# A change to a kernel

A Trainium2 kernel in raw Bass. Each change is traced through the code before it is run; then its result is given, and at the end why.

## The inputs

From the reference program:

~~~python
kernel_name = 'mk_gps_d1_gnn_r8_c30f04'
~~~

The reference program's inputs, by name, type and shape:

~~~text
x: float32 [1250, 512]
src: int32 [20000]
dst: int32 [20000]
L0_gnn_eps: float32 []
L0_gnn_W1: float32 [512, 1024]
L0_gnn_b1: float32 [1024]
L0_gnn_g1: float32 [1024]
L0_gnn_be1: float32 [1024]
L0_gnn_W2: float32 [1024, 512]
L0_gnn_b2: float32 [512]
L0_gnn_g2: float32 [512]
L0_gnn_be2: float32 [512]
L0_mix_Wq: float32 [512, 512]
L0_mix_bq: float32 [512]
L0_mix_Wk: float32 [512, 512]
L0_mix_bk: float32 [512]
L0_mix_Wv: float32 [512, 512]
L0_mix_bv: float32 [512]
L0_mix_Wp: float32 [512, 512]
L0_mix_bp: float32 [512]
L0_ffn_hash_proj: float32 [4, 512, 64]
L0_ffn_W1: float32 [64, 512, 256]
L0_ffn_W2: float32 [64, 256, 512]
~~~

## The kernel

This version passes the check below. Parts that the changes do not touch are left out, as marked.

~~~python
import concourse.bass as bass
from concourse import mybir
from contextlib import ExitStack
F32 = mybir.dt.float32
I32 = mybir.dt.int32
U32 = mybir.dt.uint32
BF16 = mybir.dt.bfloat16
F16 = mybir.dt.float16
F32R = mybir.dt.float32r
ALU = mybir.AluOpType
ACT = mybir.ActivationFunctionType
AX = mybir.AxisListType
N = 1250
NT = 10
D = 512
# ... lines 16 to 24 left out
NX, NY = 9, 6
CH = [(0, 418), (418, 416), (834, 416)]
NEXP = 64
CAP = 156
def rows(i):
    return min(128, N - 128 * i)
# ... lines 31 to 44 left out
def front_schedule():
# ... lines 46 to 65 left out
        xt = k - (3.0 if i else 1.5)
# ... lines 67 to 116 left out
    at(last + 0.3, "wide")
# ... lines 118 to 120 left out
        at(last + 4.3 + 2.6 * i, "pa", i)
    for t in range(8):
# ... lines 123 to 128 stand in the diff
        for b in banks:
            filled[b] += 1
        plan[key] = [(b, filled[b]) for b in banks]
    mix, nb = 0, 0
    for step in order:
        kind = step[0]
        if kind == "xt":
# ... lines 136 to 154 left out
        elif kind in ("flag", "z"):
            fill(step, 6 if kind == "flag" else (4, 5, 0)[step[1]])
        elif kind == "kvt":
            fill(step, 0)
        elif kind in ("m", "p"):
            fill(step, nb % 8)
            nb += 1
    for t in range(8):
# ... lines 163 to 177 stand in the diff
    for step in expert_order():
        r = step[1]
        fill(step, {"tr": 0, "up": 2, "down": 4, "hid": 6}[step[0]] + r % 2)
    return plan
def expert_order():
    order = [("tr", 0)]
# ... lines 184 to 190 left out
def gnn_mix_moe(nc, x_in, edg_in, chk_in, low_in, w1g, w2g, wqkvp, hp_in, vec_in, brow_in, cst_in, we_in, out):
    xn_d = nc.dram_tensor("xn_rows", [N, D], F32, kind="Internal").ap()
    xx_d = nc.dram_tensor("xx_rows", [N, D], F32, kind="Internal").ap()
    y_d = nc.dram_tensor("y_rows", [2 * N, D], F32, kind="Internal").ap()
    with ExitStack() as ctx:
        def sb(name, shape, dt=F32):
            return ctx.enter_context(nc.sbuf_tensor(name, shape, dt))
        def sem(name):
            return ctx.enter_context(nc.semaphore("s_" + name))
        mm, transpose = nc.tensor.matmul, nc.tensor.transpose
        V, A, G = nc.vector, nc.scalar, nc.gpsimd
# ... lines 202 to 206 left out
        BIG1 = sb("BIG1", [128, SPLIT])
        BIG2 = sb("BIG2", [128, END - SPLIT])
        def big(first, size):
            return BIG1[:, first:first + size] if first < SPLIT else BIG2[:, first - SPLIT:first - SPLIT + size]
# ... lines 211 to 215 left out
        XA = sb("XA", [128, NT, D])
        CST = sb("CST", [128, 743])
        VEC = sb("VEC", [128, 45])
        XG4 = sb("XG4", [128, D])
        KSUM = sb("KSUM", [128, D])
        KVB = sb("KVB", [128, 4, 128])
        KSB = sb("KSB", [128, 4, 128])
# ... lines 223 to 226 left out
        FLAGI = sb("FLAGI", [1, 4], I32)
        EST = sb("EST", [128, 4])
        DC = sb("DC", [128, 2])
        IC = sb("IC", [128, 2], I32)
        ST = sb("ST", [128, NT, 6])
        MV = sb("MV", [128, NT, 2])
        RR = sb("RR", [128, NT])
        NM = sb("NM", [128, NT])
# ... lines 235 to 241 left out
        TRIB = sb("TRIB", [128, 128], BF16)
        ONEB = sb("ONEB", [128, 128], BF16)
        TIDX = sb("TIDX", [128, 32], I32)
        SCIDX = sb("SCIDX", [128, 32], I32)
        PS = ctx.enter_context(nc.psum_tensor("PS", [128, 8, 512], F32))
        IDN = CST[:, 0:128]
        TRI = CST[:, 128:256]
        IOTA = CST[:, 256:544]
# ... lines 250 to 256 stand in the diff
        bv = VEC[:, 41:45]
        XT0, XN0, AT0, QT0, KK0, TM0, RW0, BR0, OH0 = 0, 10000, 20240, 27896, 32896, 34944, 36992, 41088, 42112
# ... lines 259 to 295 left out
        H2 = by(big(XT0, 5000), 4)
        HP = by(big(XT0 + 5000, 1024), 4)
        ZERO = KVB[:, :, :].rearrange("p r e -> p (r e)")
        XNF = XN
        GXW = big(TM0, 512)
        OHW = big(TM0 + 512, 256)
# ... lines 302 to 340 stand in the diff
        HT = TM2[:, 3, :].rearrange("p (s d) -> p s d", s=2)
        XTT = [a[:, :, :].rearrange("p r e -> p (r e)") for a in (KSB, KVB)]
        YS = [RB[:, 0:512], RB[:, 512:1024], *RT5[NX - 4:NX + NY - 6]]
# ... lines 344 to 349 left out
        order = front_schedule()
        plan = bank_plan(order)
        ro = expert_order()
        def at_of(key):
            return plan[key][0]
        full = [sem(f"full{b}") for b in range(8)]
        moved = [sem(f"moved{b}") for b in range(8)]
        sd_row = [sem(f"d_row{i}") for i in range(NT)]
        sd_edg, sd_cst, sd_vec, sd_brow, sd_w1, sd_hp, sd_w2, sd_yz, sd_out = (
            sem("d_" + n) for n in ("edg", "cst", "vec", "brow", "w1", "hp", "w2", "yz", "out"))
        sd_w = {n: sem("d_w" + n) for n in "kvqp"}
        sd_xxs = [sem(f"d_xxs{q}") for q in range(4)]
        sd_we = [sem(f"d_we{q}") for q in range(NR)]
        sd_xg = [sem(f"d_xg{q}") for q in range(NX)]
        sd_ys = [sem(f"d_ys{q}") for q in range(NY)]
        (s_pool, s_key, s_dif, s_oh, s_soa, s_sod, s_koh, s_st, s_sq, s_rr, s_xn, s_xh, s_xl, s_res0, s_kr, s_ke,
         s_phi, s_ksum, s_g, s_ope, s_qr, s_qe, s_q, s_atr, s_agg, s_hth, s_htl, s_qz, s_qzl,
         s_kvt, s_mh) = (
# ... lines 368 to 377 stand in the diff
        ra.update({n: fu[n] for n in ("idx", "row", "dve")})
        M2 = CAP - 64
        EX = big(20240, 2048)
        L2 = big(22288, 20 * M2).rearrange("p (a q) -> p a q", a=20)
        R2F = big(24336, 20 * NEXP).rearrange("p (a e) -> p a e", a=20)
        V2 = big(26384, NEXP)[0:M2, :]
# ... lines 384 to 386 left out
        IT, IS = big(26640, 1)[0:M2, :].bitcast(I32), big(26641, 1)[0:M2, :].bitcast(I32)
# ... lines 388 to 404 left out
        def tensor(pe):
# ... lines 406 to 409 left out
            def bank(key):
                b, use = at_of(key)
                if use > 1:
                    pe.wait_ge(moved[b], use - 1)
                return b, use
# ... lines 415 to 559 left out
            for t in range(8):
                for c, (o, w) in enumerate(CH):
                    b, use = bank(("h1", t, c))
                    if c == 0:
                        pe.wait_ge(s_w1s, t + 1)
                    if t == 0:
                        pe.wait_ge(s_htl, 4 * c + 4)
                    for k in range(4):
                        f = slice(128 * k, 128 * k + 128)
# ... lines 569 to 574 stand in the diff
                    for c, (o, w) in enumerate(CH):
                        b, use = at_of(("h2", t, c))
                        if ks[0] == 0:
                            pe.wait_ge(moved[b], use - 1)
                        for k in ks:
                            if t == 0 and c == 0:
                                pe.wait_ge(s_w2s, k + 1)
                                pe.wait_ge(s_h1s, k + 1)
                            ins = products(PS[:, b, 0:w], W2H[:, k, f], W2L[:, k, f], H1H[k][:, o:o + w], H1L[k][:, o:o + w],
# ... lines 584 to 631 stand in the diff
                mm(PS[:, b, 0:32], LQ[:, j, :], RPH[:, j, :], start=(j == 0), stop=False)
                ins = mm(PS[:, b, 0:32], LQ[:, j, :], RPL[:, j, :], start=False, stop=(j == 19))
            ins.then_inc(full[b], 1)
            b, use = at_of("most")
            pe.wait_ge(moved[b], use - 1)
            pe.wait_ge(s_most, 1)
            transpose(PS[0:1, b, 0:128], EST[:, 3:4], IDN).then_inc(full[b], 1)
            for step in ro:
# ... lines 640 to 642 left out
                if kind == "tr":
                    pe.wait_ge(sd_xg[r % NX], 16 * (r // NX + 1))
                    for k in range(4):
                        ins = transpose(PS[:, b, 128 * k:128 * k + 128], XG[r % NX][:, 128 * k:128 * k + 128], IDN)
                elif kind == "up":
# ... lines 648 to 652 left out
                    for k in range(4):
                        for j in range(2):
                            buf = ring[slot(2 * r + j)]
# ... lines 656 to 675 left out
        def vector(dve):
            done = [0]
            def link(ins):
                done[0] += 1
                ins.then_inc(s_link, 1)
                dve.wait_ge(s_link, done[0])
# ... lines 682 to 866 left out
            def norm(t, s, m, key, buf, gam, bet):
# ... lines 868 to 874 left out
                V.tensor_scalar(m[:, 2:3], m[:, 1:2], 1e-5, None, ALU.add).then_inc(s_nv, 1)
                dve.wait_ge(s_ns, t + 1)
# ... lines 877 to 879 left out
                V.tensor_tensor(m[:, 7:8], bet, m[:, 6:7], ALU.subtract).then_inc(s_nb, 1)
            for t in range(8):
                if t >= 2:
                    dve.wait_ge(s_relu, t - 1)
# ... lines 884 to 889 left out
                V.tensor_tensor(W2L[:, t, :], W2[:, t, :], W2Hf[:, t, :], ALU.subtract).then_inc(s_w2s, 1)
                for q in ([t - 1] if t else []) + ([7] if t == 7 else []):
                    for c, (o, w) in enumerate(CH):
# ... lines 893 to 999 stand in the diff
            dve.wait_ge(moved[b], use)
            V.tensor_copy(FLAGI[0:1, 1:2], FLAG[0:1, 1:2]).then_inc(s_res, 1)
# ... lines 1002 to 1015 left out
            most = dve.value_load(FLAGI[0:1, 1:2], min_val=0, max_val=2 * N)
# ... lines 1017 to 1024 left out
        def scalar(act):
# ... lines 1026 to 1033 left out
            for step in order:
# ... lines 1035 to 1113 left out
                elif kind == "qzh":
# ... lines 1115 to 1117 left out
                    A.copy(QZH[:, r, o:o + w], QT[:, r, o:o + w]).then_inc(s_qz, 1)
                elif kind == "hth":
# ... lines 1120 to 1122 left out
                    A.copy(HTH[:, f, o:o + w], XT[:, f, o:o + w]).then_inc(s_hth, 1)
                elif kind == "mh":
                    r, (b, use) = step[1], at_of(("m", step[1]))
                    act.wait_ge(full[b], use)
                    A.copy(MH[:, r, :], PS[:, b, :]).then_inc(s_mh, 1)
                elif kind == "w1h":
                    t = step[1]
                    if t == 0:
                        act.wait_ge(sd_w1, 16)
                    A.copy(W1H[:, t, :], W1[:, t, :]).then_inc(s_w1h, 1)
            def norm(t, m, buf):
# ... lines 1134 to 1140 stand in the diff
                    act.wait_ge(full[b], use)
                    A.activation(H1[t][:, o:o + w], PS[:, b, 0:w], ACT.Identity, bias=b1[:, t:t + 1]).then_inc(moved[b], 1)
                norm(t, BMV[:, t % 2, :], H1[t])
                for q in ([t - 1] if t else []) + ([7] if t == 7 else []):
                    act.wait_ge(s_relu, q + 1)
# ... lines 1146 to 1148 left out
                    for c, (o, w) in enumerate(CH):
                        A.copy(H1H[q][:, o:o + w], H1[q][:, o:o + w]).then_inc(s_h1h, 1)
            for t in range(4):
                for c, (o, w) in enumerate(CH):
                    b, use = at_of(("h2", t, c))
# ... lines 1154 to 1179 stand in the diff
                if kind == "tr":
                    act.wait_ge(full[b], use)
# ... lines 1182 to 1189 stand in the diff
                    if r >= 2:
                        bh, uh = at_of(("hid", r - 2))
                        act.wait_ge(full[bh], uh)
                    A.activation(HG[:, s, :], PS[:, b, 0:256], ACT.Gelu).then_inc(moved[b], 1)
            end_of_experts(act)
            most = act.value_load(FLAGI[0:1, 1:2], min_val=0, max_val=2 * N)
# ... lines 1196 to 1203 left out
            act.wait_ge(sd_yz, 16 * 20)
            act.wait_ge(sd_out, 16 * NT)
        def gpsimd(pool):
            G.memset(MV[:, :, :], 1.0).then_inc(s_pool, 1)
            G.memset(big(AT0, 6390), 0.0)
            G.memset(EPS[:, :], 1e-5).then_inc(s_pool, 1)
            G.memset(ONEB[:, :], 1.0).then_inc(s_pool, 1)
            G.memset(KVB[:, 0, :], 1.0).then_inc(s_pool, 1)
            for step in order:
                kind = step[0]
                if kind == "phi":
# ... lines 1215 to 1217 left out
                    if i == 0:
                        G.tensor_copy(KSUM[:, :], u).then_inc(s_ksum, 1)
                    else:
                        pool.wait_ge(s_ksum, i)
                        G.tensor_tensor(KSUM[0:n, :], KSUM[0:n, :], u, ALU.add).then_inc(s_ksum, 1)
                elif kind == "wide":
                    pool.wait_ge(s_key, NKEY["flag"])
                    far = pool.value_load(FLAGI[0:1, 0:1], min_val=0, max_val=2000)
                    with pool.If(far >= WIN):
                        wide_pool(pool)
# ... lines 1228 to 1249 stand in the diff
            pool.wait_ge(moved[b], use)
            pool.wait_ge(sd_yz, 16 * 20)
            for r in range(32):
                if r + NX < 32:
# ... lines 1254 to 1260 left out
            most = pool.value_load(FLAGI[0:1, 1:2], min_val=0, max_val=2 * N)
# ... lines 1262 to 1314 left out
            def link(ins):
                n[0] += 1
                ins.then_inc(ra["dve"], 1)
                eng.wait_ge(ra["dve"], n[0])
# ... lines 1319 to 1352 left out
        def wide_pool(eng):
            eng.wait_ge(ra["s"], 16 * NT)
            with eng.Fori(0, ET):
                eng.wait_ge(ra["idx"], 1)
                eng.sem_clear(ra["idx"])
                G.indirect_dma_start(out=GXW, out_offset=None, in_=xn_d[:, :],
                                     in_offset=bass.IndirectOffsetOnAxis(ap=IC[:, 0:1], axis=0)).then_inc(fu["xg"], 16)
# ... lines 1360 to 1385 left out
        def full_dve(eng):
            n = [0]
            def link(ins):
# ... lines 1389 to 1399 stand in the diff
            link(V.tensor_copy(V2, PS[0:M2, 0, 0:NEXP]))
            link(V.tensor_scalar(V3, V2, 1.0, -1.0, ALU.max, ALU.add))
            link(V.tensor_copy(T2, V3))
            link(V.tensor_scalar(T2, T2, 1, None, ALU.arith_shift_right))
            link(V.tensor_scalar(V3, V2, 0.5, 8192.0, ALU.is_lt, ALU.mult))
            link(V.scalar_tensor_tensor(V3, V2, -1.0, V3, ALU.add, ALU.add))
            link(V.tensor_copy(S2, V3))
            eng.sem_clear(fu["dve"])
            with eng.Fori(0, NEXP) as e:
# ... lines 1409 to 1415 left out
                V.tensor_copy(XTT[0][:, :].rearrange("p (k n) -> p k n", k=4)[:, :, 0:M2],
                              PS[:, 0, :].rearrange("p (k n) -> p k n", k=4)[:, :, 0:M2]).then_inc(fu["xc"], 1)
# ... lines 1418 to 1421 left out
        def full_pool(eng):
            with eng.Fori(0, NEXP):
                take(eng, "idx", 1)
                G.indirect_dma_start(out=XG[0][0:M2, :], out_offset=None, in_=xx_d[:, :],
                                     in_offset=bass.IndirectOffsetOnAxis(ap=IT, axis=0)).then_inc(fu["xg"], 16)
# ... lines 1427 to 1470 left out
def constants(np):
# ... lines 1472 to 1475 left out
    c[:, 256:544] = np.arange(288)[None, :]
    c[:, 544:672] = (p[:, None] // 64) == (p[None, :] // 64)
# ... lines 1478 to 1484 stand in the diff
            c[:, 702 + 2 * i + k] = v // 16 * 16
            c[:, 722 + 2 * i + k] = v % 16
    return c
def kernel(**inputs):
# ... lines 1489 to 1510 left out
    brow = np.concatenate([np.broadcast_to(g[k][None, :], (128, D)) for k in ("L0_mix_bk", "L0_mix_bp")],
                          axis=1)
# ... lines 1513 to 1524 left out
    ins, args = {}, []
# ... lines 1526 to 1533 left out
~~~

## The check

Each version is built for the chip and then run in the instruction-level simulator with its race detector on. The run must end, and the outputs must be finite and agree with the reference within bounds. A version can fail by a data race, a semaphore race, a deadlock, NaN or inf, wrong values, a read of memory that it has not written, or a refusal by the build. The simulator fills memory that was never written with NaN and refuses most reads of bytes that still belong to an earlier tile.

## Change 1, to the kernel above

~~~diff
--- before.py
+++ after.py
@@ -123,6 +123,24 @@
         at(last + 4.4 + 2.6 * t, "w1h", t)
         at(last + 5.4 + 2.6 * t, "w1l", t)
     return [step for _, _, step in sorted(due)]
+GROUPS = [(0, 4), (4, 8), (8, NT)]
+ARGMAX = [(0, 6), (6, NT)]
+STATS = [(0, 6), (6, NT)]
+def route_order():
+    order = [("lgp", 0), ("lgp", 1), ("lgp", 2)]
+    for i in range(6):
+        order += [("rt", i), ("lgt", i)] if i < 3 else [("lgp", i), ("lgt", i), ("rt", i)]
+        order += [("lgc", i), ("xac", i), ("sta", i)]
+    order += [("rv", 0), ("am", 0)]
+    for i in (6, 7):
+        order += [("rt", i), ("xac", i)]
+    for i in range(6, NT):
+        order += [("lgp", i), ("lgt", i), ("lgc", i)]
+    order += [("rs", 0), ("sta", 6), ("sta", 7), ("am", 1)] + [("nrm", i) for i in range(4)]
+    for i in (8, 9):
+        order += [("rt", i), ("xac", i)]
+    order += [("pick",), ("nrm", 4), ("nrm", 5), ("sta", 8), ("sta", 9), ("rv", 1), ("rs", 1)]
+    return order + [("nrm", i) for i in range(6, NT)]
 def bank_plan(order):
     filled, plan = [0] * 8, {}
     def fill(key, *banks):
@@ -163,15 +181,16 @@
         for c in range(3):
             fill(("h1", t, c), nb % 8)
             nb += 1
+    keys = []
     for t in range(4):
-        for c in range(3):
-            fill(("h2", t, c), nb % 8)
-            nb += 1
-    for i in range(-2, NT + 3):
-        for key, q in (("rt", i + 2), ("rc", i - 2), ("rb", i - 1)):
-            if 0 <= q < NT:
-                fill((key, q), nb % 8)
-                nb += 1
+        keys += [("h2", t, c) for c in range(3)]
+        keys += [("xat", t - 1, g) for g in range(3)] if t else []
+        keys += ["hpm"] if t == 1 else []
+    keys += [("xat", 3, g) for g in range(3)]
+    keys += [({"lgp": "lg", "rt": "rt"}[step[0]], step[1]) for step in route_order() if step[0] in ("lgp", "rt")]
+    for key in keys:
+        fill(key, nb % 8)
+        nb += 1
     for key in ("below0", "below1", "slots", "most"):
         fill(key, nb % 8)
         nb += 1
@@ -250,7 +269,6 @@
         BD = CST[:, 544:672]
         VAL = CST[:, 672:682]
         AID = CST[:, 682:702]
-        AHI, ALO = CST[:, 702:722], CST[:, 722:742]
         ONE = CST[:, 742:743]
         b1, g1, be1 = VEC[:, 0:8], VEC[:, 8:16], VEC[:, 16:24]
         b2, g2, be2, bq = VEC[:, 24:28], VEC[:, 28:32], VEC[:, 32:36], VEC[:, 36:40]
@@ -302,39 +320,37 @@
         IOTAW = IOTA[:, 0:250]
         TM2 = by(big(40720, 2048), 4)
         RB = big(42768, 1152)
-        MX = RB[:, 0:320].rearrange("p (i h e) -> p i h e", i=NT, h=4)
-        MI = RB[:, 320:640].bitcast(U32).rearrange("p (i h e) -> p i h e", i=NT, h=4)
-        LG = RB[:, 640:1152].rearrange("p (s n) -> p s n", s=2)
-        XX = [TM2[:, 0, :], TM2[:, 1, :], XG4[:, :], KSB[:, :, :].rearrange("p r e -> p (r e)")]
+        XX = [TM2[:, 0, :], XG4[:, :], *(a[:, :, :].rearrange("p r e -> p (r e)") for a in (KSB, KVB))]
         RT = big(XT0, 4608)
-        S1 = big(18312, 1416)
+        LG = big(41232, 2560).rearrange("p (a e) -> p a e", a=4 * NT)
+        WIN1, WIN2 = (big(43792 + 160 * q, 160).rearrange("p (i a b) -> p i a b", i=NT, a=4) for q in range(2))
+        IOTB, REV = big(44112, 32).bitcast(BF16), big(44144, 32).bitcast(BF16)
+        AHL = big(44176, 20).bitcast(BF16)
+        AHI, ALO = AHL[:, 0:20], AHL[:, 20:40]
+        S1 = big(18312, 1928)
         off = [0]
         def scr(n):
             off[0] += n
             return S1[:, off[0] - n:off[0]]
-        SC8 = scr(80).rearrange("p (i e) -> p i e", i=NT)
-        T8 = scr(80).rearrange("p (i e) -> p i e", i=NT)
-        TI = scr(80).bitcast(U32).rearrange("p (i e) -> p i e", i=NT)
-        CAND = scr(40).rearrange("p (i h) -> p i h", i=NT)
-        TOP = scr(20).rearrange("p (i k) -> p i k", i=NT)
-        SEL = scr(20).rearrange("p (i k) -> p i k", i=NT)
-        SELI = scr(20).bitcast(I32)
-        ODD = scr(20)
-        PAIR = scr(20)
-        POS = scr(20).rearrange("p (i k) -> p i k", i=NT)
-        QP = scr(20)
+        IOTAQ = scr(64).bitcast(F16)
+        BEFORE = scr(16).rearrange("p (a b) -> p a b", a=4)
+        SAME = scr(20)
+        MX, IR, RANK = scr(40), scr(40), scr(40)
+        PICK = scr(80).rearrange("p (i k h) -> p i k h", i=NT, k=2)
+        REST = scr(20)
+        SEL = scr(10).bitcast(BF16)
+        SELI, ODDI = scr(20).bitcast(I32), scr(20).bitcast(I32)
+        ODD, SIGN, BASE, PAIR = scr(20), scr(20), scr(20), scr(20)
+        RAW, POSf, QS = scr(20), scr(20), scr(20)
+        QP = scr(10).bitcast(F16)
+        OHS = scr(320).bitcast(BF16).rearrange("p (i e) -> p i e", i=NT)
+        EQB = scr(768).bitcast(BF16).rearrange("p (a e) -> p a e", e=NEXP)
         OHE = RT[:, 0:640].bitcast(BF16).rearrange("p (i k e) -> p i k e", i=NT, k=2)
-        OHS = scr(320).bitcast(BF16).rearrange("p (i e) -> p i e", i=NT)
         PRD = RT[:, 640:1920].rearrange("p (i k e) -> p i k e", i=NT, k=2)
         LQ = RT[:, 1920:3200].bitcast(BF16).rearrange("p (a q) -> p a q", a=20)
-        RP = RT[:, 3200:3520].bitcast(BF16).rearrange("p (a r) -> p a r", a=20)
-        RPH = RT[:, 3520:3840].bitcast(BF16).rearrange("p (a r) -> p a r", a=20)
-        VIDX = RT[:, 3840:3904].rearrange("p (a r) -> p a r", a=2)
-        RPL = scr(320).bitcast(BF16).rearrange("p (a r) -> p a r", a=20)
-        SAME = scr(10).rearrange("p (i k) -> p i k", i=NT)
-        SELf = SEL.rearrange("p i k -> p (i k)")
-        POSf = POS.rearrange("p i k -> p (i k)")
-        EQ = T8.rearrange("p i (k h) -> p i k h", k=2)
+        RP, RPH, RPL = (RT[:, 3200 + 320 * q:3520 + 320 * q].bitcast(BF16).rearrange("p (a r) -> p a r", a=20)
+                        for q in range(3))
+        VIDX = RT[:, 4200:4264].rearrange("p (a r) -> p a r", a=2)
         RT5 = [RT[:, q:q + D] for q in range(0, 4608, D)]
         XG = [TM2[:, 0, :], TM2[:, 1, :], TM2[:, 2, :], XG4[:, :], *RT5[0:NX - 4]]
         HG = S1[:, 900:1412].rearrange("p (s d) -> p s d", s=2)
@@ -368,10 +384,10 @@
             sem(n) for n in ("pool", "key", "dif", "oh", "soa", "sod", "koh", "st", "sq", "rr", "xn", "xh", "xl", "res0",
                              "kr", "ke", "phi", "ksum", "g", "ope", "qr", "qe", "q", "atr",
                              "agg", "hth", "htl", "qz", "qzl", "kvt", "mh"))
-        (s_link, s_w1h, s_w1s, s_w2s, s_nv, s_ns, s_nb, s_relu, s_h1h, s_h1s, s_rb, s_rv, s_rs, s_xx, s_best, s_ohs, s_lq,
+        (s_link, s_w1h, s_w1s, s_w2s, s_nv, s_ns, s_nb, s_relu, s_h1h, s_h1s, s_rv, s_rs, s_nrm, s_nrm2, s_sel, s_par, s_lgz, s_ohs, s_lq,
          s_tidx, s_res, s_most) = (
-            sem(n) for n in ("link", "w1h", "w1s", "w2s", "nv", "ns", "nb", "relu", "h1h", "h1s", "rb", "rv", "rs", "xx",
-                             "best", "ohs", "lq", "tidx", "res", "most"))
+            sem(n) for n in ("link", "w1h", "w1s", "w2s", "nv", "ns", "nb", "relu", "h1h", "h1s", "rv", "rs", "nrm", "nrm2", "sel",
+                             "par", "lgz", "ohs", "lq", "tidx", "res", "most"))
         fu = {n: sem("fu_" + n) for n in
               ("load", "idx", "w", "row", "xt", "xc", "up", "gelu", "down", "yc", "sc", "xg", "ys", "hid", "dve", "tab", "end")}
         ra = {n: sem("ra_" + n) for n in ("one", "sum", "end", "x", "t", "u", "s")}
@@ -569,6 +585,14 @@
                         ins = products(PS[:, b, 0:w], W1H[:, t, f], W1L[:, t, f], HTH[:, k, o:o + w], HTL[:, k, o:o + w],
                                        k == 0, k == 3)
                     ins.then_inc(full[b], 1)
+            def rows_of_x(f):
+                pe.wait_ge(s_res0, NT)
+                for g, (a, e) in enumerate(GROUPS):
+                    b, use = bank(("xat", f, g))
+                    for i in range(a, e):
+                        ins = transpose(PS[:, b, 128 * (i - a):128 * (i - a) + rows(i)], XA[0:rows(i), i, 128 * f:128 * f + 128],
+                                        IDN[0:rows(i), 0:rows(i)])
+                    ins.then_inc(full[b], 1)
             for t in range(4):
                 f = slice(128 * t, 128 * t + 128)
                 for ks in (range(4), range(4, 8)):
@@ -584,48 +608,52 @@
                                            k == 0, k == 7)
                         if ks[0] == 4:
                             ins.then_inc(full[b], 1)
-            for i in range(-2, NT + 3):
-                if i + 2 < NT:
-                    q, n, (b, use) = i + 2, rows(i + 2), at_of(("rt", i + 2))
-                    pe.wait_ge(moved[b], use - 1)
+                if t:
+                    rows_of_x(t - 1)
+                if t == 1:
+                    pe.wait_ge(sd_hp, 16)
+                    pe.wait_ge(s_pool, 6)
+                    b, use = bank("hpm")
                     for k in range(4):
-                        if q == 0:
-                            pe.wait_ge(s_relu, 8 + k + 1)
-                        ins = transpose(PS[0:n, b, 128 * k:128 * k + 128], H2[:, k, 128 * q:128 * q + n], IDN)
+                        ins = mm(PS[:, b, 0:256], XG4[:, 0:128], HP[:, k, :], start=(k == 0), stop=(k == 3))
                     ins.then_inc(full[b], 1)
-                if 0 <= i - 2 < NT:
-                    q, n, (b, use) = i - 2, rows(i - 2), at_of(("rc", i - 2))
-                    xt = TM2[:, 2 + q % 2, :].rearrange("p (k n) -> p k n", k=4)
-                    bx, ux = at_of(("rb", q))
+            rows_of_x(3)
+            for step in route_order():
+                kind = step[0]
+                if kind in ("lgp", "lgt"):
+                    i, n, g = step[1], rows(step[1]), step[1] // 4
+                    if kind == "lgp":
+                        b, use = bank(("lg", i))
+                        bh, uh = at_of("hpm")
+                        pe.wait_ge(moved[bh], uh)
+                    b, use = at_of(("lg", i))
+                    for t in range(3) if kind == "lgp" else (3,):
+                        bx, ux = at_of(("xat", t, g))
+                        pe.wait_ge(moved[bx], ux)
+                        ins = mm(PS[0:n, b, 0:256], H2[:, t, 128 * i:128 * i + n], HP[:, t, :], start=(t == 0), stop=(t == 3))
+                    if kind == "lgt":
+                        ins.then_inc(full[b], 1)
+                elif kind == "rt":
+                    i, n, (b, use) = step[1], rows(step[1]), bank(step)
+                    bx, ux = at_of(("xat", 3, i // 4))
                     pe.wait_ge(moved[bx], ux)
-                    if q == 0:
-                        pe.wait_ge(sd_hp, 16)
-                    pe.wait_ge(moved[b], use - 1)
                     for k in range(4):
-                        ins = mm(PS[0:n, b, 0:256], xt[:, k, 0:n], HP[:, k, :], start=(k == 0), stop=(k == 3))
-                    ins.then_inc(full[b], 1)
-                if 0 <= i - 1 < NT:
-                    q, n, (b, use) = i - 1, rows(i - 1), at_of(("rb", i - 1))
-                    pe.wait_ge(s_xx, q + 1)
-                    pe.wait_ge(moved[b], use - 1)
-                    for k in range(4):
-                        ins = transpose(PS[:, b, 128 * k:128 * k + n], XX[q % 4][0:n, 128 * k:128 * k + 128],
-                                        IDN[0:n, 0:n])
+                        ins = transpose(PS[0:n, b, 128 * k:128 * k + 128], H2[:, k, 128 * i:128 * i + n], IDN)
                     ins.then_inc(full[b], 1)
             pe.wait_ge(s_pool, 3)
             pe.wait_ge(s_ohs, 2)
-            for i in range(NT):
-                b, use = at_of(f"below{i // 5}")
-                o = 64 * (i % 5)
-                if i % 5 == 0:
-                    pe.wait_ge(moved[b], use - 1)
-                for j in range(i):
-                    mm(PS[:, b, o:o + 64], ONEB[:, :], OHS[:, j, :], start=(j == 0), stop=False)
-                ins = mm(PS[:, b, o:o + 64], TRIB[:, :], OHS[:, i, :], start=(i == 0), stop=True)
-                if i % 5 == 4:
-                    ins.then_inc(full[b], 1)
-            b, use = at_of("slots")
-            pe.wait_ge(moved[b], use - 1)
+            b, use = bank("below0")
+            mm(PS[:, b, 0:512], TRIB[:, :], OHS[:, 0:8, :], start=True, stop=False)
+            for q in range(1, 8):
+                ins = mm(PS[:, b, 64 * q:512], ONEB[:, :], OHS[:, 0:8 - q, :], start=False, stop=(q == 7))
+            ins.then_inc(full[b], 1)
+            b, use = bank("below1")
+            mm(PS[:, b, 0:128], TRIB[:, :], OHS[:, 8:10, :], start=True, stop=False)
+            for q in range(1, 9):
+                mm(PS[:, b, 0:128], ONEB[:, :], OHS[:, 8 - q:10 - q, :], start=False, stop=False)
+            mm(PS[:, b, 64:128], ONEB[:, :], OHS[:, 0, :], start=False, stop=True).then_inc(full[b], 1)
+            b, use = bank("slots")
+            pe.wait_ge(s_par, 6)
             for j in range(20):
                 if j % 10 == 0:
                     pe.wait_ge(s_lq, j // 10 + 1)
@@ -893,107 +921,121 @@
                         dve.wait_ge(s_h1h, 3 * q + c + 1)
                         ins = V.tensor_tensor(H1L[q][:, o:o + w], H1[q][:, o:o + w], H1Hf[q][:, o:o + w], ALU.subtract)
                     ins.then_inc(s_h1s, 1)
+            def add_x(f):
+                for g, (a, e) in enumerate(GROUPS):
+                    o, w = 128 * a, min(128 * e, N) - 128 * a
+                    b, use = at_of(("xat", f, g))
+                    dve.wait_ge(full[b], use)
+                    dve.wait_ge(s_relu, 9 + f if f < 3 else 12 + g)
+                    V.tensor_tensor(H2[:, f, o:o + w], H2[:, f, o:o + w], PS[:, b, 0:w], ALU.add).then_inc(moved[b], 1)
+            V.tensor_copy(TRIB[:, :], TRI).then_inc(s_ohs, 1)
+            V.tensor_copy(IOTB, IOTA[:, 0:64])
+            V.tensor_scalar(REV, IOTA[:, 0:64], -1.0, 64.0, ALU.mult, ALU.add)
+            V.tensor_copy(AHL, CST[:, 702:742])
+            V.tensor_copy(IOTAQ[:, 0:64], IOTA[:, 0:64])
+            V.tensor_scalar(IOTAQ[:, 64:128], IOTA[:, 64:128], -1.0, 63.0, ALU.mult, ALU.add)
+            V.tensor_tensor(BEFORE, IOTA[:, 0:4].unsqueeze(1).broadcast_to([128, 4, 4]),
+                            IOTA[:, 0:4].unsqueeze(2).broadcast_to([128, 4, 4]), ALU.is_lt)
+            link(V.memset(SAME, 0.0))
             for t in range(4):
                 if t >= 2:
                     dve.wait_ge(s_relu, 8 + t - 1)
                 norm(8 + t, t % 2, BMV[:, t % 2, :], ("h2", t), H2[:, t, :], g2[:, t:t + 1], be2[:, t:t + 1])
-            V.tensor_copy(TRIB[:, :], TRI).then_inc(s_ohs, 1)
-            link(V.memset(RB[:, 0:640], 0.0))
-            link(V.memset(MV[:, :, :], 1.0))
-            for i in range(-2, NT + 3):
-                a, d = 0 <= i < NT, 0 <= i - 3 < NT
-                if a:
-                    n, (b, use) = rows(i), at_of(("rt", i))
-                    if i == 0:
-                        dve.wait_ge(s_res0, NT)
+                if t:
+                    add_x(t - 1)
+                if t == 1:
+                    b, use = at_of("hpm")
                     dve.wait_ge(full[b], use)
-                    V.tensor_tensor(XA[0:n, i, :], PS[0:n, b, :], XA[0:n, i, :], ALU.add).then_inc(moved[b], 1)
-                if d:
-                    q, m = i - 3, rows(i - 3)
-                    l = [LG[0:m, q % 2, 64 * h:64 * h + 64] for h in range(4)]
-                    bl, ul = at_of(("rc", q))
-                    dve.wait_ge(moved[bl], ul)
-                    for h in range(4):
-                        ins = V.max(MX[0:m, q, h, :], l[h])
-                    ins.then_inc(s_rb, 1)
-                if a:
+                    V.tensor_tensor(HP, HP, PS[:, b, 0:256].unsqueeze(1).broadcast_to([128, 4, 256]),
+                                    ALU.subtract).then_inc(moved[b], 1)
+            V.memset(LG[96:128, 36:40, :], 0.0).then_inc(s_lgz, 1)
+            add_x(3)
+            def pick():
+                mx = MX.rearrange("p (i h) -> p i h", i=NT)
+                other = mx.unsqueeze(2).broadcast_to([128, NT, 4, 4])
+                own = mx.unsqueeze(3).broadcast_to([128, NT, 4, 4])
+                V.tensor_tensor(WIN1, other, own, ALU.is_ge)
+                link(V.tensor_tensor(WIN2, other, own, ALU.is_gt))
+                link(V.tensor_tensor(WIN1, WIN1, BEFORE.unsqueeze(1).broadcast_to([128, NT, 4, 4]), ALU.mult))
+                link(V.tensor_tensor(WIN1, WIN1, WIN2, ALU.max))
+                link(V.tensor_reduce(RANK.unsqueeze(2), WIN1.rearrange("p i a b -> p (i a) b"), AX.X, ALU.add))
+                link(V.tensor_tensor(PICK, RANK.rearrange("p (i h) -> p i h", i=NT).unsqueeze(2).broadcast_to([128, NT, 2, 4]),
+                                     IOTA[:, 0:2].unsqueeze(1).unsqueeze(3).broadcast_to([128, NT, 2, 4]), ALU.is_equal))
+                link(V.tensor_tensor(PICK, PICK, IR.rearrange("p (i h) -> p i h", i=NT).unsqueeze(2).broadcast_to([128, NT, 2, 4]),
+                                     ALU.mult))
+                link(V.tensor_reduce(REST.unsqueeze(2), PICK.rearrange("p i k h -> p (i k) h"), AX.X, ALU.add))
+                V.scalar_tensor_tensor(SEL.rearrange("p (i k) -> p i k", i=NT), REST.rearrange("p (i k) -> p i k", i=NT), -1.0,
+                                       VAL.unsqueeze(2).broadcast_to([128, NT, 2]), ALU.mult, ALU.add).then_inc(s_sel, 1)
+                dve.wait_ge(s_sel, 1)
+                b, use = at_of(("rt", NT - 1))
+                dve.wait_ge(full[b], use)
+                link(V.tensor_tensor(OHE, IOTB.unsqueeze(1).unsqueeze(1).broadcast_to([128, NT, 2, NEXP]),
+                                     SEL.rearrange("p (i k) -> p i k", i=NT).unsqueeze(3).broadcast_to([128, NT, 2, NEXP]),
+                                     ALU.is_equal))
+                V.tensor_tensor(OHS, OHE[:, :, 0, :], OHE[:, :, 1, :], ALU.add).then_inc(s_ohs, 1)
+                link(V.tensor_copy(SELI, SEL))
+                V.tensor_scalar(ODDI, SELI, 1, None, ALU.bitwise_and).then_inc(s_sel, 1)
+                dve.wait_ge(s_sel, 2)
+                V.tensor_scalar(SELI, SELI, 1, None, ALU.arith_shift_right).then_inc(s_sel, 1)
+                pairs = SEL.rearrange("p (i k) -> p i k", i=NT)
+                V.tensor_tensor(SAME.rearrange("p (i k) -> p i k", i=NT)[:, :, 1:2], pairs[:, :, 0:1], pairs[:, :, 1:2],
+                                ALU.is_equal).then_inc(s_sel, 1)
+                dve.wait_ge(s_sel, 3)
+                link(V.tensor_copy(PAIR, SELI))
+                V.tensor_tensor(RP, IOTA[:, 0:32].unsqueeze(1).broadcast_to([128, 20, 32]),
+                                PAIR.unsqueeze(2).broadcast_to([128, 20, 32]), ALU.is_equal).then_inc(s_sel, 1)
+            for step in route_order():
+                kind = step[0]
+                if kind == "am":
+                    a, e = ARGMAX[step[1]]
+                    m = slice(4 * a, 4 * e)
+                    b, use = at_of(("lg", e - 1))
                     dve.wait_ge(moved[b], use)
-                    V.bn_stats(ST[0:n, i, :], XA[0:n, i, :]).then_inc(s_st, 1)
-                if d:
-                    dve.wait_ge(s_rb, q + 1)
-                    for h in range(2):
-                        V.max_index(MI[0:m, q, h, :], MX[0:m, q, h, :], l[h])
-                if a:
-                    dve.wait_ge(s_st, NT + i + 1)
-                    link(V.bn_aggr(MV[0:n, i, :], ST[0:n, i, :]))
-                if d:
-                    V.max_index(MI[0:m, q, 2, :], MX[0:m, q, 2, :], l[2])
-                if a:
-                    V.tensor_scalar(RR[:, i:i + 1], MV[:, i, 1:2], 1e-5, None, ALU.add).then_inc(s_rv, 1)
-                if d:
-                    V.max_index(MI[0:m, q, 3, :], MX[0:m, q, 3, :], l[3]).then_inc(s_best, 1)
-                if 0 <= i - 1 < NT:
-                    q, n = i - 1, rows(i - 1)
-                    dve.wait_ge(s_rs, q + 1)
-                    link(V.reciprocal(RR[:, q:q + 1], RR[:, q:q + 1]))
-                    if q >= 4:
-                        bx, ux = at_of(("rb", q - 4))
-                        dve.wait_ge(full[bx], ux)
-                        dve.wait_ge(sd_xxs[q % 4], 16 * (q // 4))
-                    V.tensor_scalar(XX[q % 4][0:n, :], XA[0:n, q, :], MV[0:n, q, 0:1], RR[0:n, q:q + 1], ALU.subtract,
-                                    ALU.mult).then_inc(s_xx, 1)
-            dve.wait_ge(s_best, NT)
-            link(V.memset(SC8[:, :, 4:8], -3.0e38))
-            link(V.tensor_copy(SC8[:, :, 0:4], MX[:, :, :, 0]))
-            link(V.tensor_copy(CAND, MI[:, :, :, 0]))
-            for i in range(NT):
-                ins = V.max(T8[:, i, :], SC8[:, i, :])
-            link(ins)
-            for i in range(NT):
-                ins = V.max_index(TI[:, i, :], T8[:, i, :], SC8[:, i, :])
-            link(ins)
-            link(V.tensor_copy(TOP, TI[:, :, 0:2]))
-            link(V.tensor_tensor(EQ, IOTA[:, 0:4].unsqueeze(1).unsqueeze(1).broadcast_to([128, NT, 2, 4]),
-                                 TOP.unsqueeze(3).broadcast_to([128, NT, 2, 4]), ALU.is_equal))
-            link(V.tensor_tensor(EQ, EQ, CAND.unsqueeze(2).broadcast_to([128, NT, 2, 4]), ALU.mult))
-            link(V.tensor_reduce(SELf.unsqueeze(2), EQ.rearrange("p i k h -> p (i k) h"), AX.X, ALU.add))
-            link(V.scalar_tensor_tensor(SEL, VAL.unsqueeze(2).broadcast_to([128, NT, 2]), -1000.0, SEL, ALU.mult, ALU.add))
-            link(V.tensor_tensor(OHE, IOTA[:, 0:NEXP].unsqueeze(1).unsqueeze(1).broadcast_to([128, NT, 2, NEXP]),
-                                 SEL.unsqueeze(3).broadcast_to([128, NT, 2, NEXP]), ALU.is_equal))
-            V.tensor_tensor(OHS, OHE[:, :, 0, :], OHE[:, :, 1, :], ALU.add).then_inc(s_ohs, 1)
-            link(V.tensor_copy(SELI, SELf))
-            link(V.tensor_scalar(PAIR.bitcast(I32), SELI, 1, None, ALU.arith_shift_right))
-            link(V.tensor_copy(PAIR, PAIR.bitcast(I32)))
-            link(V.tensor_tensor(RP, IOTA[:, 0:32].unsqueeze(1).broadcast_to([128, 20, 32]),
-                                 PAIR.unsqueeze(2).broadcast_to([128, 20, 32]), ALU.is_equal))
-            V.tensor_scalar(ODD.bitcast(I32), SELI, 1, None, ALU.bitwise_and)
-            link(V.tensor_tensor(RPH, RP, AHI.unsqueeze(2).broadcast_to([128, 20, 32]), ALU.mult))
-            link(V.tensor_copy(ODD, ODD.bitcast(I32)))
-            link(V.tensor_tensor(RPL, RP, ALO.unsqueeze(2).broadcast_to([128, 20, 32]), ALU.mult))
-            link(V.tensor_tensor(SAME, SEL[:, :, 0:1], SEL[:, :, 1:2], ALU.is_equal))
-            for h in range(2):
-                b, use = at_of(f"below{h}")
-                hs = slice(5 * h, 5 * h + 5)
-                before = PS[:, b, 0:320].rearrange("p (i e) -> p i e", i=5).unsqueeze(2).broadcast_to([128, 5, 2, NEXP])
+                    wide = [128, 4 * (e - a), NEXP]
+                    link(V.tensor_reduce(MX[:, m].unsqueeze(2), LG[:, m, :], AX.X, ALU.max))
+                    eq = EQB[:, 0:4 * (e - a), :]
+                    link(V.tensor_tensor(eq, LG[:, m, :], MX[:, m].unsqueeze(2).broadcast_to(wide), ALU.is_equal))
+                    link(V.tensor_tensor(eq, eq, REV.unsqueeze(1).broadcast_to(wide), ALU.mult))
+                    link(V.tensor_reduce(IR[:, m].unsqueeze(2), eq, AX.X, ALU.max))
+                elif kind == "sta":
+                    i, n, (b, use) = step[1], rows(step[1]), at_of(("rt", step[1]))
+                    dve.wait_ge(moved[b], use)
+                    link(V.bn_stats(ST[0:n, i, :], XA[0:n, i, :]))
+                    V.bn_aggr(MV[0:n, i, :], ST[0:n, i, :]).then_inc(s_st, 1)
+                elif kind == "rv":
+                    a, e = STATS[step[1]]
+                    dve.wait_ge(s_st, NT + e)
+                    V.tensor_scalar(RR[:, a:e], MV[:, a:e, 1], 1e-5, None, ALU.add).then_inc(s_rv, 1)
+                elif kind == "rs":
+                    a, e = STATS[step[1]]
+                    dve.wait_ge(s_rs, step[1] + 1)
+                    link(V.reciprocal(RR[:, a:e], RR[:, a:e]))
+                    V.scalar_tensor_tensor(NM[:, a:e], MV[:, a:e, 0], -1.0, RR[:, a:e], ALU.mult, ALU.mult).then_inc(s_nrm, 1)
+                elif kind == "pick":
+                    pick()
+            for q, (i, e) in enumerate(((0, 8), (8, NT))):
+                b, use = at_of(f"below{q}")
+                before = PS[:, b, 0:64 * (e - i)].rearrange("p (i e) -> p i e", e=NEXP).unsqueeze(2).broadcast_to(
+                    [128, e - i, 2, NEXP])
                 dve.wait_ge(full[b], use)
-                V.tensor_tensor(PRD[:, hs, :, :], OHE[:, hs, :, :], before, ALU.mult).then_inc(moved[b], 1)
+                V.tensor_tensor(PRD[:, i:e, :, :], OHE[:, i:e, :, :], before, ALU.mult).then_inc(moved[b], 1)
                 dve.wait_ge(moved[b], use)
-            link(V.tensor_reduce(POSf.unsqueeze(2), PRD.rearrange("p i k e -> p (i k) e"), AX.X, ALU.add))
-            link(V.tensor_tensor(POS[:, :, 1:2], POS[:, :, 1:2], SAME, ALU.add))
-            link(V.scalar_tensor_tensor(QP, ODD, 64.0, POSf, ALU.mult, ALU.add))
-            link(V.tensor_scalar(ODD, POSf, 64.0, 1000.0, ALU.is_ge, ALU.mult))
-            link(V.tensor_tensor(QP, QP, ODD, ALU.add))
+            link(V.tensor_reduce(RAW.unsqueeze(2), PRD.rearrange("p i k e -> p (i k) e"), AX.X, ALU.add))
+            dve.wait_ge(s_par, 4)
+            link(V.tensor_tensor(QS, RAW, SIGN, ALU.mult))
+            link(V.tensor_tensor(QP, QS, BASE, ALU.add))
             for h in range(2):
                 hs = slice(10 * h, 10 * h + 10)
-                V.tensor_tensor(LQ[:, hs, :], IOTA[:, 0:128].unsqueeze(1).broadcast_to([128, 10, 128]),
+                V.tensor_tensor(LQ[:, hs, :], IOTAQ.unsqueeze(1).broadcast_to([128, 10, 128]),
                                 QP[:, hs].unsqueeze(2).broadcast_to([128, 10, 128]), ALU.is_equal).then_inc(s_lq, 1)
+            link(V.tensor_tensor(POSf, RAW, SAME, ALU.add))
+            V.tensor_reduce(EST[:, 3:4], POSf, AX.X, ALU.max).then_inc(s_most, 1)
             b, use = at_of("slots")
             dve.wait_ge(full[b], use)
-            link(V.tensor_scalar(TIDX[:, :], PS[:, b, 0:32], 1.0, -1.0, ALU.max, ALU.add))
-            V.tensor_scalar(TIDX[:, :], TIDX[:, :], 1, None, ALU.arith_shift_right).then_inc(s_tidx, 1)
             link(V.tensor_scalar(VIDX[:, 1, :], PS[:, b, 0:32], 0.5, 8192.0, ALU.is_lt, ALU.mult))
             V.scalar_tensor_tensor(SCIDX[:, :], PS[:, b, 0:32], -1.0, VIDX[:, 1, :], ALU.add, ALU.add).then_inc(moved[b], 1)
-            V.tensor_reduce(EST[:, 3:4], POSf, AX.X, ALU.max).then_inc(s_most, 1)
+            dve.wait_ge(moved[b], use)
+            V.tensor_scalar(TIDX[:, :], SCIDX[:, :], 1, None, ALU.arith_shift_right).then_inc(s_tidx, 1)
             b, use = at_of("most")
             dve.wait_ge(full[b], use)
             V.tensor_reduce(FLAG[0:1, 1:2], PS[0:1, b, 0:128], AX.X, ALU.max).then_inc(moved[b], 1)
@@ -1134,7 +1176,9 @@
                 act.wait_ge(s_nv, t + 1)
                 A.activation(m[:, 3:4], m[:, 2:3], ACT.Sqrt).then_inc(s_ns, 1)
                 act.wait_ge(s_nb, t + 1)
-                A.activation(buf, buf, ACT.Relu, bias=m[:, 7:8], scale=m[:, 5:6]).then_inc(s_relu, 1)
+                for a, e in GROUPS if t == 11 else [(0, NT)]:
+                    part = buf[:, 128 * a:min(128 * e, N)]
+                    A.activation(part, part, ACT.Relu, bias=m[:, 7:8], scale=m[:, 5:6]).then_inc(s_relu, 1)
             for t in range(8):
                 for c, (o, w) in enumerate(CH):
                     b, use = at_of(("h1", t, c))
@@ -1154,26 +1198,33 @@
                     act.wait_ge(full[b], use)
                     A.activation(H2[:, t, o:o + w], PS[:, b, 0:w], ACT.Identity, bias=b2[:, t:t + 1]).then_inc(moved[b], 1)
                 norm(8 + t, BMV[:, t % 2, :], H2[:, t, :])
-            for i in range(-2, NT + 3):
-                if 0 <= i - 2 < NT:
-                    q, n, (b, use) = i - 2, rows(i - 2), at_of(("rc", i - 2))
+            for step in route_order():
+                kind = step[0]
+                if kind == "lgc":
+                    i, n, (b, use) = step[1], rows(step[1]), at_of(("lg", step[1]))
+                    if i == NT - 1:
+                        act.wait_ge(s_lgz, 1)
                     act.wait_ge(full[b], use)
-                    if q >= 2:
-                        act.wait_ge(s_best, q - 1)
-                    A.copy(LG[0:n, q % 2, :], PS[0:n, b, 0:256]).then_inc(moved[b], 1)
-                if 0 <= i < NT:
-                    act.wait_ge(s_rv, i + 1)
-                    A.activation(RR[:, i:i + 1], RR[:, i:i + 1], ACT.Sqrt).then_inc(s_rs, 1)
-                if 0 <= i - 1 < NT:
-                    q, n, (b, use) = i - 1, rows(i - 1), at_of(("rb", i - 1))
-                    xt = TM2[:, 2 + q % 2, :].rearrange("p (k n) -> p k n", k=4)
-                    act.wait_ge(s_xx, q + 1)
-                    act.dma_start(xx_d[128 * q:128 * q + n, :], XX[q % 4][0:n, :]).then_inc(sd_xxs[q % 4], 16)
+                    A.copy(LG[0:n, 4 * i:4 * i + 4, :].rearrange("p h e -> p (h e)"), PS[0:n, b, 0:256]).then_inc(moved[b], 1)
+                elif kind == "xac":
+                    i, n, (b, use) = step[1], rows(step[1]), at_of(("rt", step[1]))
                     act.wait_ge(full[b], use)
-                    if q >= 2:
-                        bc, uc = at_of(("rc", q - 2))
-                        act.wait_ge(full[bc], uc)
-                    A.copy(xt[:, :, 0:n], PS[:, b, :].rearrange("p (k n) -> p k n", k=4)[:, :, 0:n]).then_inc(moved[b], 1)
+                    A.copy(XA[0:n, i, :], PS[0:n, b, :]).then_inc(moved[b], 1)
+                elif kind == "rs":
+                    a, e = STATS[step[1]]
+                    act.wait_ge(s_rv, step[1] + 1)
+                    A.activation(RR[:, a:e], RR[:, a:e], ACT.Sqrt).then_inc(s_rs, 1)
+                elif kind == "nrm":
+                    i, n = step[1], rows(step[1])
+                    if i == 0:
+                        act.wait_ge(sd_yz, 16 * 20)
+                    act.wait_ge(s_nrm, 1 + (i >= STATS[0][1]))
+                    if i >= 4:
+                        act.wait_ge(sd_xxs[i % 4], 16 * (i // 4))
+                    A.activation(XX[i % 4][0:n, :], XA[0:n, i, :], ACT.Identity, bias=NM[0:n, i:i + 1],
+                                 scale=RR[0:n, i:i + 1]).then_inc(s_nrm2, 1)
+                    act.wait_ge(s_nrm2, i + 1)
+                    act.dma_start(xx_d[128 * i:128 * i + n, :], XX[i % 4][0:n, :]).then_inc(sd_xxs[i % 4], 16)
             for step in ro:
                 kind, r, (b, use) = step[0], step[1], at_of(step)
                 s = r % 2
@@ -1182,8 +1233,6 @@
                     if r >= 2:
                         bu, uu = at_of(("up", r - 2))
                         act.wait_ge(full[bu], uu)
-                    else:
-                        act.wait_ge(sd_yz, 16 * 20)
                     A.copy(XTT[s][:, :], PS[:, b, :]).then_inc(moved[b], 1)
                 elif kind == "up":
                     act.wait_ge(full[b], use)
@@ -1228,22 +1277,35 @@
             b, use = at_of(("m", 3))
             pool.wait_ge(full[b], use)
             G.memset(ZERO, 0.0).then_inc(s_pool, 1)
+            G.memset(XG4[:, 0:128], 1.0 / D).then_inc(s_pool, 1)
             def gather_pair(r):
                 G.indirect_dma_start(out=XG[r % NX], out_offset=None, in_=xx_d[:, :],
-                                     in_offset=bass.IndirectOffsetOnAxis(ap=TIDX[:, r:r + 1], axis=0)
-                                     ).then_inc(sd_xg[r % NX], 16)
+                                     in_offset=bass.IndirectOffsetOnAxis(ap=TIDX[:, r:r + 1], axis=0),
+                                     bounds_check=N - 1, oob_is_err=False).then_inc(sd_xg[r % NX], 16)
             def scatter_pair(r):
                 b, use = at_of(("down", r))
                 pool.wait_ge(moved[b], use)
                 G.indirect_dma_start(out=y_d[:, :], out_offset=bass.IndirectOffsetOnAxis(ap=SCIDX[:, r:r + 1], axis=0),
                                      in_=YS[r % NY], in_offset=None, bounds_check=2 * N - 1,
                                      oob_is_err=False).then_inc(sd_ys[r % NY], 16)
+            step = [0]
+            def chain(ins):
+                step[0] += 1
+                ins.then_inc(s_par, 1)
+                pool.wait_ge(s_par, step[0])
+            pool.wait_ge(s_sel, 4)
+            chain(G.tensor_copy(ODD, ODDI))
+            chain(G.tensor_scalar(SIGN, ODD, -2.0, 1.0, ALU.mult, ALU.add))
+            chain(G.tensor_tensor(BASE, SAME, SIGN, ALU.mult))
+            chain(G.tensor_tensor(BASE, BASE, ODD, ALU.subtract))
+            pool.wait_ge(s_sel, 5)
+            chain(G.tensor_tensor(RPH, RP, AHI.unsqueeze(2).broadcast_to([128, 20, 32]), ALU.mult))
+            chain(G.tensor_tensor(RPL, RP, ALO.unsqueeze(2).broadcast_to([128, 20, 32]), ALU.mult))
             pool.wait_ge(s_tidx, 1)
             for sm, value in stored(sd_xxs, NT - 1, 4):
                 pool.wait_ge(sm, value)
-            for key in (("rc", NT - 1), ("rt", NT - 1), "slots"):
-                b, use = at_of(key)
-                pool.wait_ge(full[b], use)
+            b, use = at_of("slots")
+            pool.wait_ge(full[b], use)
             for r in range(NX):
                 gather_pair(r)
             b, use = at_of("slots")
@@ -1389,11 +1451,11 @@
                 n[0] += 1
                 ins.then_inc(fu["dve"], 1)
                 eng.wait_ge(fu["dve"], n[0])
-            link(V.tensor_scalar(QP, POSf, -64.0, None, ALU.add))
+            link(V.tensor_scalar(QS, POSf, -64.0, None, ALU.add))
             link(V.tensor_tensor(L2, IOTA[:, 0:M2].unsqueeze(1).broadcast_to([128, 20, M2]),
-                                 QP.unsqueeze(2).broadcast_to([128, 20, M2]), ALU.is_equal))
+                                 QS.unsqueeze(2).broadcast_to([128, 20, M2]), ALU.is_equal))
             link(V.tensor_tensor(R2F, IOTA[:, 0:NEXP].unsqueeze(1).broadcast_to([128, 20, NEXP]),
-                                 SELf.unsqueeze(2).broadcast_to([128, 20, NEXP]), ALU.is_equal))
+                                 SEL.unsqueeze(2).broadcast_to([128, 20, NEXP]), ALU.is_equal))
             link(V.tensor_tensor(R2F, R2F, AID.unsqueeze(2).broadcast_to([128, 20, NEXP]), ALU.mult))
             V.memset(DC[:, 0:1], 0.0).then_inc(fu["tab"], 1)
             take(eng, "up", 1)
@@ -1478,7 +1540,7 @@
     c[:, 742] = 1
     c[:, 743:871] = p[:, None] % 32 == 16 * (p[None, :] // 64)
     for i in range(NT):
-        c[:, 672 + i] = (128 * i + p) >= N
+        c[:, 672 + i] = 64 - 1000 * ((128 * i + p) >= N)
         for k in range(2):
             v = 2 * (128 * i + p) + k + 1
             c[:, 682 + 2 * i + k] = v
~~~

### Trace

1. Hunks, in order.
- New `GROUPS`, `ARGMAX`, `STATS` and `route_order()`, a shared step list.
- `bank_plan`: keys `rb`/`rc` go; `xat`, `hpm` and `lg` come.
- Constants: `AHI`, `ALO` become bf16 copies; `VAL` becomes 64 or -936.
- Layout: `LG`, `WIN1`, `WIN2`, `IOTB`, `REV`, `AHL`, `S1`, `RT` and `XX` are re-cut.
- Semaphores: `s_nrm`, `s_nrm2`, `s_sel`, `s_par`, `s_lgz` replace `s_rb`, `s_xx`, `s_best`.
- PE: `rows_of_x`, `hpm`, logits straight from `H2`, wide `below` matmuls.
- DVE: `add_x`, batched argmax, `pick`, new slot encoding, `TIDX` from `SCIDX`.
- ACT: split Relu for t=11, logits copy, `XA` copy, normalisation and stores.
- Pool: `XG4` memset, the `s_par` chain, bounded gather.
- Full path: `QS` and bf16 `SEL`.

2. Bank order. Keys run h2 t0, h2 t1, xat0 (3), hpm, h2 t2, xat1, h2 t3, xat2, xat3, then lg/rt in `route_order`. PE issues h2 t, `rows_of_x(t-1)`, then hpm at t=1: the same order. Counting from h2 t0 as 0, h2 t2 is 10..12 and reuses banks of 2, 3, 4, all moved by ACT. xat1 is 13..15 and reuses 5, 6, 7; 6 and 7 are xat0 groups 0 and 1, moved in DVE's `add_x(0)`, which precedes norm(10). h2 t3 (16..18) needs 8 (xat0 group 2) and 9 (hpm), both released before norm(10). xat3 (22..24) needs 14, 15, 16. No cycle.

3. Relu counts. Eight h1 increments, then `s_relu` = 9, 10, 11 for t=8..10 and 12, 13, 14 for the parts of t=11. `9 + f if f < 3 else 12 + g` names exactly those values. Group widths are 512, 512, 226, and PSUM holds 128+98=226 columns in the last. Closed.

4. Could `rt` overwrite or miss part of `H2`? `rt` waits only for `("xat", 3, i//4)`, but `lgp` of the same group, earlier on PE, waited for t=0..2. For rt 6 the group is 1, covered by lgp 4. For rt 8, lgp 8 comes earlier. ACT's `XA` overwrite follows full[rt], and PE completes matmuls in program order, so every xat read of `XA` is over.

5. Router mathematics. `hpm` multiplies `XG4[:, 0:128]` = 1/512 by the four k blocks, giving column means of `HP` on every partition. DVE subtracts them and lgp waits `moved[bh]`. The logits then lack only the positive row factor rstd, which leaves argmax and head ranking unchanged. Writer of `XG4`: Pool's memset, the sixth visible `s_pool` increment (MV, EPS, ONEB, KVB, ZERO, XG4), matching `pe.wait_ge(s_pool, 6)`. Whether left-out Pool lines also increment is not shown.

6. Route streams, deadlock test. ACT: lgc0, xac0, ..., lgc 6..9, rs0, nrm 0..3, xac 8, 9, nrm 4, 5, rs1, nrm 6..9. DVE: sta 0..5, rv0, am0, rs0, sta 6, 7, am1, pick, sta 8, 9, rv1, rs1. ACT rs0 needs `s_rv` 1, issued before am0. `pick` needs full[rt 9], which depends only on bank releases by earlier ACT copies. nrm 6 needs `s_nrm` 2, after rs1. `s_st` reaches NT+6, then NT+10. No cycle, given that `sd_yz` is raised elsewhere; its issuer is left out.

7. Space in `S1`: 64+16+20+120+80+20+10+40+80+60+10+320+768 = 1608 of 1928, ending before 20240. `EQB` is 768 words = 1536 bf16 = 24×64, the larger am batch (4×6). `HG` at 900..1412 overlaps `EQB` (840..1608), but Gelu comes after gathers that wait `s_tidx`, so after am1. `RT`: OHE 0..640, PRD to 1920, LQ to 3200, RP/RPH/RPL to 4160, VIDX 4200..4264, under 4608. High words: LG 41232..43792, WIN to 44112, AHL to 44196. `END` and the owners of 44112..44196 and 18312..18412 during h2 are left out.

8. `H2` and `RT` share words 0..4608. `OHE` is written after `dve.wait_ge(full[b], use)` for rt 9, PE's last read of `H2` (all lgt precede rt 8). Closed.

9. Tile 9 has 98 rows. Are rows 98..127 of `LG` NaN? `V.memset(LG[96:128, 36:40, :], 0.0)` starts at a quadrant, and ACT's lgc 9 waits `s_lgz`. `MV` there keeps Pool's initial 1.0. `SEL` there is -936 minus REST, below zero even after bf16 rounding, so OHE and RP are zero.

10. Argmax. `REV`=64-e, the max over equal entries gives 64-first index, and `SEL`=64-that. Rank counts `b<a` with >= and any b with >, so first wins ties. Each dependent DVE step is linked or waits on `s_sel`, as the Trainium skill's VectorE page requires for a same-engine read after write.

11. `s_sel` order: SEL 1, ODDI 2, shift 3, SAME 4, RP 5. The shift overwrites `SELI` only after wait 2; PAIR reads after wait 3, and the VectorE queue is strict FIFO. Pool waits 4, then 5; each Pool step waits on `s_par`. DVE waits 4 for SIGN and BASE; PE waits 6 for RPH and RPL.

12. Slot code. Even expert: pos+same. Odd: -(pos+same)-1. `IOTAQ` holds 0..63, then -1..-64. Overflow matches nothing. fp16 is exact at these sizes; AHI reaches 2496=156×16, exact in bf16.

13. `below0`: TRIB on blocks 0..7 with start, then ONEB shifted by q=1..7 adds every earlier block. `below1`: q=1..8 gives block 8 blocks 7..0 and block 9 blocks 8..1; the last matmul adds block 0. Only a 64-column slice carries stop; the Trainium skill's PSUM page says last_mm behaves the same as no flag.

14. Empty slots: PS=0 gives SCIDX 8191 and TIDX 4095, past N-1, so the gather skips those rows. Does XG then hold unwritten bytes? XG 0 is XX[0], XG 3 is XX[1], both written on 128 rows; XG 1, 2 lie in LG; RT5[0:5] lies in OHE, PRD and LQ, all fully written. Finite stale rows stay in their own token column, and the scatter skips index 8191.

15. Gather overwrites: `sd_xxs` covers stores from TM2[0] and XG4; full[slots] covers LQ; `s_tidx` covers LG, OHE, PRD. KSB and KVB reuse by `XTT` follows PE's `sd_xg` wait, which follows Pool's store waits. nrm 0 waits `sd_yz` before XX[3]=KVB. Those removed waits are replaced.

16. Weighing. Every visible order closes. The riskiest new access is the bounded gather leaving old rows in `XG`, closed by step 14. What remains is unseen layout: early writes to `S1` and `IOTB`, and other readers of `VAL`. The forecast is a pass.

Verdict before the run: it passes the check (chance of passing: 75 in 100).

### Result

The version passed the check.

## Why change 1 passed

A near version failed with a data race:

~~~text
RaceCondition: Single-core race (core 0)
READ(BIG1) without proper synchronization with prior op WRITE(BIG1) which is DVE instruction #659, but this READ is only synchronized with DVE instructions through #656.
Prior Instruction I-4458 : DVE TensorTensor wait:S[s_relu]>=12 out=[dt.float32@BIG1_set+3750:[[20240, 128], [1, 512]]] in=[dt.float32@BIG1_set+3750:[[20240, 128], [1, 512]], dt.float32@PS_set+2048:[[4096, 128], [1, 512]]] op=AluOpType.add  update:S[s_moved4]++1
[cut]
~~~

From that version to this one:

~~~diff
--- before.py
+++ after.py
@@ -636,4 +636,6 @@
                 elif kind == "rt":
                     i, n, (b, use) = step[1], rows(step[1]), bank(step)
+                    bx, ux = at_of(("xat", 3, i // 4))
+                    pe.wait_ge(moved[bx], ux)
                     for k in range(4):
                         ins = transpose(PS[0:n, b, 128 * k:128 * k + 128], H2[:, k, 128 * i:128 * i + n], IDN)
~~~

The place where this could most easily break is `("rt", 0)`. `route_order()` puts `rt` before `lgt` for i < 3, so PE transposes all four blocks of `H2` for tile 0 before `lgt` 0 has waited for block 3. Of the `xat` adds, the `lgp` steps before `rt` 0 wait only for `("xat", t, g)` with t = 0, 1, 2.

The passing version has `bx, ux = at_of(("xat", 3, i // 4))` and `pe.wait_ge(moved[bx], ux)`. `add_x(3)` raises that semaphore on the add itself.

The near version lacks those two lines. The DVE write in its message is at `BIG1_set+3750`, 512 wide, from PSUM offset 2048, after `s_relu>=12`: block 3 (3×1250), group 0, bank 4. The reader is cut off; it is likely the k = 3 transpose of `rt` 0. In the key order `rt` 0 is 28 and reuses the bank of key 20, `("xat", 2, 1)`. That wait likely explains "only synchronized with DVE instructions through #656", with group 2 of `add_x(2)`, the `LG` memset and the blamed add following.

In the printed order only `rt` 0 needs the line: every later `rt` follows an `lgt` wait for its own group. The rule, that a cross-engine read needs a wait covering the write, comes from the message and the Trainium skill's overview, where engines synchronise only through semaphores.

The trace in hindsight. The forecast was right. Step 4 decided it: it joined the wait on `("xat", 3, i//4)` with the waits of `lgp`, though it did not say that `rt` 0 precedes `lgt` 0, and step 16 named the gather as riskiest.

Step 12 is false in one figure: "AHI reaches 2496=156×16". The constants reach 2560 = 160×16 at i = 9, p = 127, k = 1; 2496 is the top for real tokens. `RP` is zero in those rows, and 2560 is exact in bf16 too. Step 6 is too narrow where it says that full[rt 9] "depends only on bank releases by earlier ACT copies": `rt` 9 also waits for `("xat", 3, 2)`, which DVE raises in `add_x(3)` before `pick`, so there is still no cycle.

Steps 5, 6, 7 and 16 rested on left-out lines: `s_pool` increments, the issuer of `sd_yz`, `END`, early users of the scratch and other readers of `VAL`. The pass settles these for the simulator only; a chip was not run.

To carry over. When one step list reorders consumers on an engine, check that the first consumer of each block has its own wait on that block's last writer, rather than one a later step performs.
